# A change to a kernel

A Trainium2 kernel in raw Bass. Each change is traced through the code before it is run; then its result is given, and at the end why.

## The inputs

From the reference program:

~~~python
kernel_name = 'mk_xattn_ffn_d2_seqx_r4_0bff32'
~~~

The reference program's inputs, by name, type and shape:

~~~text
x: float32 [8, 512, 256]
ctx_2048: float32 [8, 1024, 512]
mask_BxS2_ik0: int32 [8, 1024]
L0_xattn_Wq: float32 [256, 1024]
L0_xattn_Wkv: float32 [512, 2048]
L0_xattn_null_kv: float32 [2, 64]
L0_xattn_Wout: float32 [1024, 256]
L0_xattn_ln_scale: float32 [256]
L0_xattn_ln_bias: float32 [256]
L0_ffn_w_gate: float32 [1024, 256]
L0_ffn_w_up: float32 [1024, 256]
L0_ffn_w_down: float32 [256, 1024]
L1_xattn_b: float32 [1]
L1_ffn_w1: float32 [256, 1024]
L1_ffn_b1: float32 [1024]
L1_ffn_w2: float32 [1024, 256]
L1_ffn_b2: float32 [256]
~~~

## The kernel

This version passes the check below. Parts that the changes do not touch are left out, as marked.

~~~python
from contextlib import ExitStack
import numpy as np
import concourse.bass as bass
from concourse import mybir
from concourse.alu_op_type import AluOpType as ALU
F32 = mybir.dt.float32
F32R = mybir.dt.float32r
BF16 = mybir.dt.bfloat16
I32 = mybir.dt.int32
ACT = mybir.ActivationFunctionType
AX_X = mybir.AxisListType.X
P = 128
D = 256
DC = D // P
S = 512
QT = S // P
M = 1024
MT = M // P
C = 512
CC = C // P
SLOT = 1024
HALF = S // 2
def identity(nc, pool, ident, sem):
    nc.gpsimd.memset(ident[:, :], 0.0).then_inc(sem, 1)
    pool.wait_ge(sem, 1)
    nc.gpsimd.affine_select(out=ident[:, :], in_=ident[:, :], compare_op=ALU.not_equal, fill=1.0,
                            base=0, pattern=[[-1, P]], channel_multiplier=1).then_inc(sem, 1)
def alone(eng):
    eng.nop(nofuse=True)
def cross_attention_16(nc, batches, x, ctx, Wq, Wkv, null_kv, Wout, ln_scale, ln_bias, x1):
    HEADS, DH = 16, 64
    INNER = HEADS * DH
    PAIRS = HEADS // 2
    QUADS = PAIRS // 2
    STEPS = 8
# ... lines 36 to 42 stand in the diff
    PER_QUAD = len(EVEN) + len(ODD)
    PER_BATCH = (QUADS - 1) * PER_QUAD + len(EVEN) + len(LAST)
    assert PER_QUAD % 2 == 0 and PER_BATCH % 2 == 0
    class At:
        def __init__(self, b, q, odd, last_quad, final):
            self.b, self.q, self.odd, self.final = b, q, odd, final
            self.last_quad, self.last = last_quad, last_quad and odd == 1
            self.more = not (self.last and final)
            self.par = odd
            self.names = ((LAST if self.more else FINAL) if self.last else ODD) if odd else EVEN
# ... lines 53 to 56 left out
        def slot(self, name):
            n = len(HEAD) + odd_offset(self.odd) + self.names.index(name)
            return n % 2, self.b * (PER_BATCH // 2) + self.q * (PER_QUAD // 2) + n // 2
# ... lines 60 to 66 left out
        def step(self, s):
            return self.b * (PAIRS * STEPS) + self.q * (2 * STEPS) + (self.odd * STEPS + s)
# ... lines 69 to 94 left out
    with ExitStack() as es:
        def sb(name, shape, dt=F32):
            return es.enter_context(nc.sbuf_tensor("a_" + name, shape, dt))
        def sem(name):
            return es.enter_context(nc.semaphore("a_" + name))
        ident = sb("ident", [P, P])
        wout = sb("wout", [P, PAIRS, D])
        lnw = sb("lnw", [P, 2, D])
        null_k = sb("null_k", [P, DH])
        wn_raw = sb("wn_raw", [P, DC, HEADS])
        wn = [sb(f"wn{i}", [P, DC, HEADS], F32R) for i in "hl"]
# ... lines 106 to 108 left out
        wk = [sb(f"wk{i}", [P, CC, P], F32R) for i in "hl"]
        wq = [sb(f"wq{i}", [P, DC * 2, 2, DH], F32R) for i in "hl"]
        wv = [sb(f"wv{i}", [P, CC, 256], F32R) for i in "hl"]
        ctx_in = [sb(f"ctx_in{i}", [P, 2, C]) for i in range(2)]
        cT = [sb(f"cT{i}", [P, CC, M], F32R) for i in "hl"]
        x_in, xn = sb("x_in", [P, QT, D]), sb("xn", [P, QT, D])
        xT = [sb(f"xT{i}", [P, DC, S], F32R) for i in "hl"]
        stats, mv, rstd = ([sb(f"{n}{i}", [P, QT, w]) for i in "xy"] for n, w in (("stats", 6), ("mv", 2), ("rstd", 1)))
# ... lines 117 to 120 left out
        null_all = sb("null_all", [P, QT, HEADS])
# ... lines 122 to 127 left out
        rmat = sb("rmat", [P, 2, 2, 4, DH])
# ... lines 129 to 132 left out
        wq_all, wq_null = [t[:, :, :, :].rearrange("p e k q -> p (e k q)")[:, 0:DC * INNER].rearrange(
            "p (c n) -> p c n", c=DC) for t in pt]
        yn, xo = xn, sb("xo", [P, QT, D])
        slot = [es.enter_context(nc.psum_tensor(f"a_slot{i}", [P, SLOT], F32)) for i in range(2)]
        tb = [es.enter_context(nc.psum_tensor(f"a_tb{i}", [P, 512], F32)) for i in range(2)]
        pv = [es.enter_context(nc.psum_tensor(f"a_pv{i}", [P, 512], F32)) for i in range(2)]
        const_loaded, ident_done, null_done = sem("const_loaded"), sem("ident_done"), sem("null_done")
        null_ready = sem("null_ready")
        x_loaded, ctx_loaded = sem("x_loaded"), [sem(f"ctx_loaded{i}") for i in range(2)]
        wk_loaded, wq_loaded, wv_loaded = sem("wk_loaded"), sem("wq_loaded"), sem("wv_loaded")
        wk_split, wq_split, wv_split = sem("wk_split"), sem("wq_split"), sem("wv_split")
        slot_full, slot_free = [sem(f"slot_full{i}") for i in range(2)], [sem(f"slot_free{i}") for i in range(2)]
        tb_full, tb_free = [sem(f"tb_full{i}") for i in range(2)], [sem(f"tb_free{i}") for i in range(2)]
        hi_done = sem("hi_done")
        xn_done, ln_chain, rstd_done = sem("xn_done"), [sem(f"ln_chain{i}") for i in "xy"], [sem(f"rstd_done{i}") for i in "xy"]
        r_loaded = sem("r_loaded")
        k_hi, k_lo, q_split = sem("k_hi"), sem("k_lo"), sem("q_split")
        max_done, bias_done = sem("max_done"), sem("bias_done")
# ... lines 151 to 158 stand in the diff
        x_dram = x.rearrange("b (t p) d -> b p t d", p=P)
        x1_dram = x1.rearrange("b (t p) d -> b p t d", p=P)
        ctx_dram = ctx.rearrange("b (g t p) c -> b g p t c", p=P, t=2)
        block = es.enter_context(nc.Block())
        @block.sync
        def _(sp):
            for dst, src in ((wout[:, :, :], Wout.rearrange("(j p) d -> p j d", p=P)),
                             (lnw[:, 0, :], ln_scale.partition_broadcast(P)),
                             (lnw[:, 1, :], ln_bias.partition_broadcast(P)),
                             (null_k[:, :], null_kv[0].partition_broadcast(P)),
                             (wq_all, Wq.rearrange("(c p) n -> p c n", p=P)),
                             (null_v[0:DH, :], null_kv[1].rearrange("(d o) -> d o", o=1)),
                             (null_v[DH:P, :], null_kv[1].rearrange("(d o) -> d o", o=1))):
                sp.dma_start(dst, src).then_inc(const_loaded, 16)
# ... lines 173 to 187 left out
            def residual(b):
                if not (isinstance(b, int) and b == 0):
                    sp.wait_ge(x1_ready, b)
                    sp.dma_start(x1_dram[bass.ds(b - 1, 1)].rearrange("o p t d -> (o p) t d"), xo[:, :, :]
                                 ).then_inc(x1_stored, 16)
                    sp.wait_ge(x1_stored, b * 16)
                load_x(xo, b, r_loaded)
# ... lines 195 to 218 left out
            sp.wait_ge(x1_ready, batches)
            sp.dma_start(x1_dram[batches - 1], xo[:, :, :]).then_inc(x1_stored, 16)
            sp.wait_ge(x1_stored, 16 * batches)
        @block.gpsimd
        def _(pool):
# ... lines 224 to 227 left out
            def split(raw, parts, done, count):
                nc.gpsimd.tensor_scalar(parts[0], raw, 1.0, 0.0, ALU.mult, ALU.add).then_inc(done, 1)
                pool.wait_ge(done, count + 1)
                nc.gpsimd.tensor_tensor(parts[1], raw, parts[0].bitcast(F32), ALU.subtract).then_inc(done, 1)
            def split_weights_kq(pair):
# ... lines 233 to 237 left out
                twice = wq_raw[:, :, :].rearrange("p c (e d) -> p (c e) d", e=2).unsqueeze(2).to_broadcast(
                    [P, DC * 2, 2, DH])
# ... lines 240 to 244 left out
            def split_kq(pair, par, k_slot, q_slot):
                pool.wait_ge(slot_free[k_slot[0]], k_slot[1] + 1)
                alone(pool)
                for e in range(2):
                    nc.gpsimd.tensor_scalar(kst[par][e][:, :], k_raw[:, :], 1.0, 0.0, ALU.mult, ALU.add
                                            ).then_inc(k_hi, 1)
                pool.wait_ge(slot_free[q_slot[0]], q_slot[1] + 1)
                alone(pool)
                split(q_raw[:, :, :], [t[:, :, :] for t in qs[par]], q_split, pair * 2)
            def root(i, count):
# ... lines 255 to 260 stand in the diff
            split_weights_v(0)
            split_kq(0, 0, head_slot("K1'"), head_slot("Q'"))
            split_weights_kq(1)
            def body(at):
                if at.last and at.more:
                    root(0, at.b + 1)
                if at.more:
                    split_kq(at.pair(1), 1 - at.par, at.slot("K1'"), at.slot("Q'"))
                if not (at.last_quad and at.final):
                    split_weights_kq(at.pair(2))
                    if not at.odd:
                        i, n = at.slot("V1")
                        pool.wait_ge(slot_full[i], n + 1)
# ... lines 274 to 279 stand in the diff
            def acquire(where):
                i, n = where
                pe.wait_ge(slot_free[i], n)
                return slot[i]
            def three(out, a, b, start, stop):
                nc.tensor.matmul(out, a[0], b[0], start=start, stop=False)
                nc.tensor.matmul(out, a[0], b[1], start=False, stop=False)
                return nc.tensor.matmul(out, a[1], b[0], start=False, stop=stop)
            def context_slot(where, b, g):
                pe.wait_ge(ctx_loaded[g % 2], b * 32 + (g // 2) * 16 + 16)
                out = acquire(where)[:, :].rearrange("p (c t m) -> p c t m", c=CC, t=2)
                for c in range(CC):
                    for t in range(2):
                        mm = nc.tensor.transpose(out[:, c, t, :], ctx_in[g % 2][:, t, c * P:(c + 1) * P], ident[:, :])
                mm.then_inc(slot_full[where[0]], 1)
            def x_slot(where, b):
                pe.wait_ge(xn_done, b + 1)
                out = acquire(where)[:, :].rearrange("p (c t m) -> p c t m", c=DC, t=QT)
                for c in range(DC):
# ... lines 299 to 301 left out
            def keys(where, pair, n):
                if n == 0:
                    pe.wait_ge(wk_split, pair * 2 + 2)
                out = acquire(where)[:, 0:512]
                for c in range(CC):
                    mm = three(out, [w[:, c, :] for w in wk], [t[:, c, n * 512:(n + 1) * 512] for t in cT],
                               c == 0, c == CC - 1)
                mm.then_inc(slot_full[where[0]], 1)
            def queries(where, pair):
                pe.wait_ge(wq_split, pair * 2 + 2)
                out = acquire(where)
                for e in range(2):
                    for c in range(DC):
                        both = [w[:, c * 2 + e, :, :].rearrange("p r d -> p (r d)") for w in wq]
                        mm = three(out[:, e * S:(e + 1) * S], both, [t[:, c, :] for t in xT], c == 0, c == DC - 1)
# ... lines 317 to 327 left out
            def null_scores(where, b):
                pe.wait_ge(slot_free[where[0]], where[1] + 1)
# ... lines 330 to 346 left out
            def transposes(at, s):
                i, n = at.score_slot(s)
                pe.wait_ge(slot_free[i], n + 1)
                for k in range(2):
                    pe.wait_ge(tb_free[k], at.bank0(s) if k == 0 else at.step(s))
# ... lines 352 to 355 left out
            def weighted_values(at, h, quarter):
                if quarter == 0:
                    pe.wait_ge(tb_free[0], at.bank0(4 * h + 3) + 1)
                    pe.wait_ge(tb_free[1], at.step(4 * h + 3) + 1)
                    if h == 0:
                        at_even = at.even()
                        for name in ("V0", "V1"):
                            i, n = at_even.slot(name)
                            pe.wait_ge(slot_free[i], n + 1)
                    pe.wait_ge(norm_done, at.half(0))
                for k in range(2 * quarter, 2 * quarter + 2):
                    for e in range(2):
                        col = at.odd * P + e * DH
                        mm = nc.tensor.matmul(pv[h][e * DH:(e + 1) * DH, 0:HALF], v[:, k, col:col + DH], pt[h][:, e, k, :],
# ... lines 370 to 381 left out
            def output(at):
                where = at.slot("OUT")
                out = acquire(where)
                pe.wait_ge(norm_done, at.half(2))
                for t in range(QT):
                    for j in range(PAIRS):
                        mm = nc.tensor.matmul(out[:, t * D:(t + 1) * D], oT[:, j, t * P:(t + 1) * P], wout[:, j, :],
# ... lines 389 to 391 left out
            for g in range(4):
                context_slot(head_slot(f"C{g}"), 0, g)
            x_slot(head_slot("X"), 0)
            for n in range(2):
                keys(head_slot(f"K{n}'"), 0, n)
            queries(head_slot("Q'"), 0)
            pe.wait_ge(const_loaded, 7 * 16)
            pe.wait_ge(null_done, 4)
            null_scores(head_slot("X"), 0)
            scores(head_slot("S0'"), 0, 0, 0)
            def body(at):
                nxt = at.pair(1)
                for s in range(STEPS):
# ... lines 405 to 417 stand in the diff
                        if s == 2:
                            queries(at.slot("Q'"), nxt)
                    if s >= 4:
                        weighted_values(at, 0, s - 4)
                    transposes(at, s)
                    if s == 7 and not at.last:
                        scores(at.slot("S0'"), nxt, 1 - at.par, 0)
                    if s == 3 and not at.odd:
# ... lines 426 to 431 left out
                if at.last:
                    if at.more:
                        queries(at.slot("Q'"), nxt)
                        null_scores(at.slot("X"), at.b + 1)
                    output(at)
                    if at.more:
                        scores(at.slot("S0'"), nxt, 1 - at.par, 0)
            all_pairs(pe, body)
        @block.scalar
        def _(act):
            def filled(where):
                i, n = where
                act.wait_ge(slot_full[i], n + 1)
                return slot[i]
            def copy_k(where, pair, n):
                src = filled(where)
                if n == 0:
                    act.wait_ge(k_lo, pair * 2)
                    act.wait_ge(k_hi, pair * 2)
                nc.scalar.copy(k_raw[:, n * 512:(n + 1) * 512], src[:, 0:512]).then_inc(slot_free[where[0]], 1)
            def copy_q(where, pair):
                src = filled(where)
                act.wait_ge(q_split, pair * 2)
                nc.scalar.copy(q_raw[:, :, :], src[:, :].rearrange("p (e m) -> p e m", e=2)
                               ).then_inc(slot_free[where[0]], 1)
            def exponent(where, step, s):
                act.wait_ge(bias_done, step + 1)
                src = filled(where)
                nc.scalar.activation(p[s % 2][:, :], src[:, :], ACT.Exp, bias=bias[:, s:s + 1], scale=SCALE,
                                     accum_out=dsum[:, s:s + 1]).then_inc(slot_free[where[0]], 1)
            def store_turned(at, s):
                act.wait_ge(tb_full[0], at.bank0(s) + 1)
                h, t, e = s // 4, (s // 2) % 2, s % 2
                nc.scalar.copy(pt[h][:, e, 0:4, t * P:(t + 1) * P],
# ... lines 466 to 469 left out
            def copy_norm(at, h):
                act.wait_ge(tb_full[0], at.bank0_norm(h) + 1)
                act.wait_ge(norm_done, at.half(h))
                nc.scalar.copy(rb[:, :, :], tb[0][:, :].rearrange("p (w q) -> p w q", w=2)).then_inc(tb_free[0], 1)
            def copy_hi(where, dst, c):
                src = filled(where)[:, :].rearrange("p (c m) -> p c m", c=c)
                nc.scalar.copy(dst, src).then_inc(hi_done, 1)
            for g in range(4):
                copy_hi(head_slot(f"C{g}"), cT[0][:, :, g * 256:(g + 1) * 256], CC)
            copy_hi(head_slot("X"), xT[0][:, :, :], DC)
            for n in range(2):
                copy_k(head_slot(f"K{n}'"), 0, n)
            copy_q(head_slot("Q'"), 0)
            exponent(head_slot("S0'"), 0, 0)
            def body(at):
                nxt = at.pair(1)
                for s in range(STEPS):
# ... lines 487 to 499 stand in the diff
                        if s == 2:
                            copy_q(at.slot("Q'"), nxt)
                    store_turned(at, s)
                    if s == 7:
                        copy_norm(at, 0)
                        if not at.last:
                            exponent(at.slot("S0'"), at.step(8), 0)
                    if s == 3 and not at.odd:
                        for i in range(2):
                            where = at.slot(f"V{i}")
                            nc.scalar.copy(v[:, 4 * i:4 * i + 4, :],
                                           filled(where)[:, :].rearrange("p (t n) -> p t n", t=4)
                                           ).then_inc(slot_free[where[0]], 1)
                    if s == 4:
                        null_exponent(at, 0)
# ... lines 515 to 523 stand in the diff
            def filled(where):
                i, n = where
                dve.wait_ge(slot_full[i], n + 1)
                return slot[i]
            def maximum(where, step, s, par):
                src = filled(where)
                nc.vector.tensor_reduce(negmax[:, s:s + 1], src[:, :], AX_X, ALU.max, negate=True
                                        ).then_inc(max_done, 1)
                dve.wait_ge(max_done, step + 1)
                nc.vector.tensor_scalar(bias[:, s:s + 1], negmax[:, s:s + 1], SCALE, neg_null[par][:, s:s + 1],
                                        ALU.mult, ALU.min).then_inc(bias_done, 1)
            def store_turned(at, s):
                dve.wait_ge(tb_full[1], at.step(s) + 1)
# ... lines 537 to 539 left out
            def key_lo(pair, par, e):
                dve.wait_ge(k_hi, pair * 2 + e + 1)
                own, other = slice(e * DH, (e + 1) * DH), slice((1 - e) * DH, (2 - e) * DH)
                nc.vector.tensor_tensor(kst[par][e][other, :], k_raw[own, :], kst[par][e][own, :].bitcast(F32),
                                        ALU.subtract).then_inc(k_lo, 1)
            def null_scores(b):
                fills = b * BANK0
                dve.wait_ge(tb_full[0], fills + 1)
                nc.vector.tensor_scalar(null_all[:, :, :], tb[0][:, 0:QT * HEADS].rearrange("p (t h) -> p t h", t=QT),
                                        -SCALE, None, ALU.mult).then_inc(tb_free[0], 1)
                dve.wait_ge(tb_free[0], fills + 1)
            def null_of_pair(pair_in_batch, pair, par):
                nc.vector.tensor_copy(neg_null[par][:, :].rearrange("p (t e) -> p t e", e=2),
                                      null_all[:, :, bass.ds(pair_in_batch * 2, 2)]).then_inc(null_ready, 1)
                dve.wait_ge(null_ready, pair + 1)
            def null_shift(at, h):
                c = slice(4 * h, 4 * h + 4)
                dve.wait_ge(bias_done, at.step(4 * h + 3) + 1)
                nc.vector.tensor_tensor(zb[:, c], bias[:, c], neg_null[at.par][:, c], ALU.subtract).then_inc(z_done, 1)
            def denominators(at, h):
# ... lines 560 to 563 left out
                dve.wait_ge(slot_free[i], k + 1)
                nc.vector.tensor_tensor(den[:, c], dsum[:, c], p0[:, c], ALU.add).then_inc(den_done, 1)
                dve.wait_ge(den_done, n + 1)
                nc.vector.reciprocal(rden[:, c], den[:, c]).then_inc(r_done, 1)
            def repeat_norms(at, h):
                c = slice(4 * h, 4 * h + 4)
                dve.wait_ge(r_done, at.half(h) * 3 + 1)
                r64 = rden[:, c].unsqueeze(2).to_broadcast([P, 4, DH])
                nc.vector.tensor_copy(rmat[:, h, 0, :, :], r64).then_inc(r_done, 1)
                nc.vector.tensor_tensor(rmat[:, h, 1, :, :], p0[:, c].unsqueeze(2).to_broadcast([P, 4, DH]), r64,
                                        ALU.mult).then_inc(r_done, 1)
            def normalise(at, h):
# ... lines 576 to 578 left out
                nc.vector.tensor_tensor(tmp[:, :], pv[h][:, 0:HALF], rb[:, 0, :], ALU.mult).then_inc(tmp_done, 1)
# ... lines 580 to 583 left out
                nc.vector.scalar_tensor_tensor(out=dst, in0=rb[:, 1, :], scalar=null_v[:, 0:1], in1=tmp[:, :],
                                               op0=ALU.mult, op1=ALU.add).then_inc(norm_done, 1)
            def statistics(i, srcs, eps, b):
                for t in range(QT):
                    nc.vector.bn_stats(stats[i][:, t, :], srcs[t]).then_inc(ln_chain[i], 1)
                dve.wait_ge(ln_chain[i], b * (2 * QT) + QT)
                alone(dve)
                for t in range(QT):
                    nc.vector.bn_aggr(mv[i][:, t, :], stats[i][:, t, :]).then_inc(ln_chain[i], 1)
                dve.wait_ge(ln_chain[i], b * (2 * QT) + 2 * QT)
                nc.vector.tensor_scalar(mv[i][:, :, 1:2], mv[i][:, :, 1:2], eps, None, ALU.add
                                        ).then_inc(rstd_done[i], 1)
            def x_statistics(b):
                dve.wait_ge(x_loaded, b * 16 + 16)
                statistics(0, [x_in[:, t, :] for t in range(QT)], 1e-5, b)
            def normalise_x(b):
                dve.wait_ge(rstd_done[0], b * 2 + 2)
                if not (isinstance(b, int) and b <= 1):
                    dve.wait_ge(x1_ready, b - 1)
                for t in range(QT):
                    ins = nc.vector.tensor_scalar(xn[:, t, :], x_in[:, t, :], mv[0][:, t, 0:1], rstd[0][:, t, :],
                                                  ALU.subtract, ALU.mult)
                ins.then_inc(xn_done, 1)
            def write_lo(where, b, g):
                parts = [t[:, :, g * 256:(g + 1) * 256] for t in cT] if g < 4 else [t[:, :, :] for t in xT]
                src = filled(where)[:, :].rearrange("p (c m) -> p c m", c=CC if g < 4 else DC)
# ... lines 610 to 648 stand in the diff
                write_lo(head_slot(f"C{g}" if g < 4 else "X"), 0, g)
            for e in range(2):
                key_lo(0, 0, e)
            null_scores(0)
            null_of_pair(0, 0, 0)
            maximum(head_slot("S0'"), 0, 0, 0)
            def body(at):
                nxt = at.pair(1)
                for s in range(STEPS):
# ... lines 658 to 678 stand in the diff
                            null_of_pair(at.q * 2 + (at.odd + 1), nxt, 1 - at.par)
                    if s == 5:
                        denominators(at, 0)
                    if s == 6:
                        repeat_norms(at, 0)
                        null_shift(at, 1)
                    if s == 7:
                        if not at.last:
                            maximum(at.slot("S0'"), at.step(8), 0, 1 - at.par)
                        denominators(at, 1)
                        repeat_norms(at, 1)
                        normalise(at, 0)
# ... lines 691 to 704 stand in the diff
    FC = F // P
    ROUND = 1.5 * 2.0 ** 23
    TAIL = 3
    with ExitStack() as es:
        def sb(name, shape, dt=F32):
            return es.enter_context(nc.sbuf_tensor("b_" + name, shape, dt))
        def sem(name):
            return es.enter_context(nc.semaphore("b_" + name))
# ... lines 713 to 717 left out
        x_in = [sb(f"x_in{i}", [P, QT, D]) for i in range(2)]
        xn, xr = sb("xn", [P, QT, D]), sb("xr", [P, QT, D])
        xq, xqT = sb("xq", [P, QT, D], BF16), sb("xqT", [P, QT, D], BF16)
        stats, mv, rstd, half = sb("stats", [P, QT, 6]), sb("mv", [P, QT, 2]), sb("rstd", [P, QT, 1]), sb("half", [P, QT, 1])
# ... lines 722 to 729 left out
        xo = [sb(f"xo{i}", [P, QT, D]) for i in range(2)]
# ... lines 731 to 759 left out
        def _(pool):
# ... lines 761 to 765 left out
            with pool.Fori(0, batches // 2) as k:
                for i in range(2):
                    b = k * 2 + i
                    pool.wait_ge(stats_done, b + 1)
                    nc.gpsimd.tensor_tensor(rstd[:, :, 0:1], mv[:, :, 1:2], half[:, :, :], ALU.pow).then_inc(rstd_done, 1)
# ... lines 771 to 833 left out
        def _(act):
            for i, (rows, cols) in enumerate(BLOCKS):
                for part in range(2):
                    act.wait_ge(wT_full, 2 * i + part + 1)
                    nc.scalar.copy(wT[i][:, part * F:(part + 1) * F], hT[:, :]).then_inc(wT_done, 1)
            with act.Fori(0, batches // 2) as k:
                for i in range(2):
                    b = k * 2 + i
                    act.wait_ge(xT_full, b + 1)
                    nc.scalar.copy(xqT[:, :, :].rearrange("p t d -> p (t d)"), xT[:, :]).then_inc(xqT_done, 1)
                    for n in range(QT + 2):
# ... lines 845 to 853 left out
                        if n >= 2:
                            m = n - 2
                            act.wait_ge(hT_full, b * QT + (m + 1))
                            nc.scalar.copy(hqT[m % 2][:, :], hT[:, :]).then_inc(hqT_done, 1)
# ... lines 858 to 861 left out
        def _(dve):
# ... lines 863 to 872 left out
            for i in range(3):
                w = raw[i][:, :]
                nc.vector.tensor_scalar(w, w, wscale[:, i:i + 1], 1.0, ALU.mult, ALU.min).then_inc(wchain, 1)
                dve.wait_ge(wchain, 3 + 2 * i)
                nc.vector.tensor_scalar(w, w, -1.0, ROUND, ALU.max, ALU.add).then_inc(wchain, 1)
                dve.wait_ge(wchain, 4 + 2 * i)
                nc.vector.tensor_scalar(wq[i][:, :], w, -ROUND, None, ALU.add).then_inc(wq_done, 1)
            def quantise_x(b, i, base):
                x = x_in[i]
                done = [0]
                def link(ins):
                    done[0] += 1
                    ins.then_inc(chain, 1)
                def linked():
                    dve.wait_ge(chain, base + done[0])
# ... lines 888 to 894 left out
                nc.vector.tensor_scalar(mv[:, :, 1:2], mv[:, :, 1:2], 1e-5, None, ALU.add).then_inc(stats_done, 1)
# ... lines 896 to 915 left out
                nc.vector.tensor_scalar(xq[:, :, :], xr[:, :, :], -ROUND, None, ALU.add).then_inc(xq_done, 1)
                assert done[0] == LINKS
            LINKS = 3 * QT + 6 + QT + 1
            def product(b, n):
                dve.wait_ge(silu_done, b * QT + (n + 1))
                nc.vector.scalar_tensor_tensor(out=h[n % 2][:, :], in0=up[:, :], scalar=uscale[:, n:n + 1],
                                               in1=sg[n % 2][:, :], op0=ALU.mult, op1=ALU.mult).then_inc(h_done, 1)
                dve.wait_ge(h_done, b * QT + (n + 1))
                base = (b * QT + n) * 4
# ... lines 925 to 927 left out
                dve.wait_ge(hchain, base + 1)
                nc.vector.tensor_scalar(hmax[:, c], hmax[:, c], 1e-5, None, ALU.max).then_inc(hchain, 1)
                dve.wait_ge(hchain, base + 2)
                nc.vector.reciprocal(hinv[:, c], hmax[:, c]).then_inc(hchain, 1)
                dve.wait_ge(hchain, base + 3)
                nc.vector.tensor_scalar(dscale[:, c], hmax[:, c], wmean[:, 2:3], 1.0 / 127.0, ALU.mult, ALU.mult
                                        ).then_inc(hchain, 1)
                nc.vector.tensor_scalar(hscale[:, c], hinv[:, c], 127.0, None, ALU.mult).then_inc(hmax_done, 1)
# ... lines 936 to 939 left out
            def add_back(b, i, n):
                dve.wait_ge(down_full, b * QT + (n + 1))
                dve.wait_ge(hmax_done, b * QT + (n + 1))
                nc.vector.scalar_tensor_tensor(out=xo[i][:, n, :], in0=down[n % 2][:, 0:D], scalar=dscale[:, n:n + 1],
                                               in1=x_in[i][:, n, :], op0=ALU.mult, op1=ALU.add).then_inc(out_done, 1)
# ... lines 945 to 957 left out
def cross_attention_8(nc, batches, x2, ctx, mask, b_logit, x3):
    HEADS, DH = 8, 32
    GH = 4
    GROUPS = HEADS // GH
# ... lines 962 to 974 left out
    class Group:
# ... lines 976 to 982 left out
        def slot(self, name):
            n = len(OPEN) + self.fills.index(name)
            return n % 2, self.index * (len(FILLS) // 2) + n // 2
# ... lines 986 to 992 left out
        def step(self, s):
            return self.index * STEPS + s
# ... lines 995 to 1022 left out
    with ExitStack() as es:
        def sb(name, shape, dt=F32):
            return es.enter_context(nc.sbuf_tensor("c_" + name, shape, dt))
        def sem(name):
            return es.enter_context(nc.semaphore("c_" + name))
# ... lines 1028 to 1033 left out
        stats, mv, rstd = sb("stats", [P, QT, 6]), sb("mv", [P, QT, 2]), sb("rstd", [P, QT, 1])
# ... lines 1035 to 1044 left out
        slot = [es.enter_context(nc.psum_tensor(f"c_slot{i}", [P, SLOT], F32)) for i in range(2)]
# ... lines 1046 to 1048 left out
        k_loaded, v_loaded, r_loaded = ([sem(f"{n}_loaded{g}") for g in range(GROUPS)] for n in "kvr")
        slot_full, slot_free = [sem(f"slot_full{i}") for i in range(2)], [sem(f"slot_free{i}") for i in range(2)]
# ... lines 1051 to 1064 left out
        def _(sp):
# ... lines 1066 to 1081 left out
            sp.dma_start(x_out[0][:, :, :], of(xg_dram, 0, 0)).then_inc(r_loaded[0], 16)
            def body(gr):
# ... lines 1084 to 1097 left out
                if not gr.last:
                    wait(sp, stored[ng], (before + 1) * 16)
                    sp.dma_start(x_out[ng][:, :, :], of(xg_dram, nb, ng)).then_inc(r_loaded[ng], 16)
# ... lines 1101 to 1105 left out
        def _(pool):
# ... lines 1107 to 1109 left out
            nc.gpsimd.tensor_scalar(identr[:, :], ident[:, :], 1.0, 0.0, ALU.mult, ALU.add).then_inc(const_done, 1)
            def root(b):
                pool.wait_ge(stats_done, b + 1)
                nc.gpsimd.tensor_tensor(rstd[:, :, 0:1], mv[:, :, 1:2], half[:, :, :], ALU.pow).then_inc(rstd_done, 1)
# ... lines 1114 to 1117 left out
            def split_keys(b, g, group):
# ... lines 1119 to 1122 left out
                nc.gpsimd.tensor_scalar(kn[:, :, 0:2, :], raw, 1.0, 0.0, ALU.mult, ALU.add).then_inc(kn_done, 1)
# ... lines 1124 to 1126 left out
            def split_queries(b, g, group):
                pool.wait_ge(xn_done, b + 1)
                alone(pool)
                for t in range(QT):
# ... lines 1131 to 1133 left out
                    nc.gpsimd.tensor_scalar(hi, raw, 1.0, 0.0, ALU.mult, ALU.add).then_inc(qn_done, 1)
                    pool.wait_ge(qn_done, group * (2 * QT) + (2 * t + 1))
                    nc.gpsimd.tensor_tensor(lo, raw, hi.bitcast(F32), ALU.subtract).then_inc(qn_done, 1)
# ... lines 1137 to 1154 left out
        def _(pe):
            def acquire(where):
                wait(pe, slot_free[where[0]], where[1])
# ... lines 1158 to 1175 left out
            def scores(where, g, s, operands=()):
                for i, n in operands:
                    pe.wait_ge(slot_free[i], n + 1)
# ... lines 1179 to 1184 left out
            def transposes(gr, s):
                pe.wait_ge(exp_done, gr.step(s) + 1)
                for k in range(2):
                    wait(pe, tb_free[k], gr.step(s))
# ... lines 1189 to 1239 left out
        def _(act):
            def copy_out(where, dst, n):
                act.wait_ge(slot_full[where[0]], where[1] + 1)
                nc.scalar.copy(dst, slot[where[0]][:, 0:n].bitcast(F32R)).then_inc(slot_free[where[0]], 1)
            def exponent(where, index, g, s):
                act.wait_ge(slot_free[where[0]], where[1] + 1)
                wait(act, tb_full[1], index * STEPS + (s - 1))
                if s % US == 0:
                    wait(act, rden_done, index * 2 + (s // US - 3))
                nc.scalar.activation(p[s % 2][:, :], masked[s % 2][:, :], ACT.Exp, bias=shift[:, s % 4:s % 4 + 1],
                                     scale=-1.0, accum_out=dsum[:, g, s // GH, s % GH:s % GH + 1]
                                     ).then_inc(exp_done, 1)
            def store_turned(gr, s):
                act.wait_ge(tb_full[0], gr.step(s) + 1)
# ... lines 1254 to 1256 left out
            def copy_sums(b, g, h, unit):
                act.wait_ge(pv_done, unit + 1)
                wait(act, pv_turned, unit)
                nc.scalar.copy(pvs[:, :], pv[h][:, 0, :]).then_inc(pv_copied, 1)
# ... lines 1261 to 1285 left out
        def _(dve):
            LINKS = 2 * QT
            def statistics(b):
                dve.wait_ge(x_loaded, b * 16 + 16)
                for t in range(QT):
                    nc.vector.bn_stats(stats[:, t, :], x_in[:, t, :]).then_inc(chain, 1)
                dve.wait_ge(chain, b * LINKS + QT)
                alone(dve)
                for t in range(QT):
                    nc.vector.bn_aggr(mv[:, t, :], stats[:, t, :]).then_inc(chain, 1)
                dve.wait_ge(chain, b * LINKS + 2 * QT)
                nc.vector.tensor_scalar(mv[:, :, 1:2], mv[:, :, 1:2], 1e-5, float(DH), ALU.add, ALU.mult
                                        ).then_inc(stats_done, 1)
            def normalise_x(b):
                dve.wait_ge(rstd_done, b * 2 + 2)
                wait(dve, qn_done, b * (GROUPS * 2 * QT))
                for t in range(QT):
                    ins = nc.vector.tensor_scalar(xn[:, t, :], x_in[:, t, :], mv[:, t, 0:1], rstd[:, t, :],
                                                  ALU.subtract, ALU.mult)
                ins.then_inc(xn_done, 1)
# ... lines 1306 to 1313 left out
            def minimum(where, index, s):
# ... lines 1315 to 1317 left out
                nc.vector.tensor_tensor_reduce(masked[s % 2][:, :], slot[where[0]][:, :], penalty[:, :], 1.0, BIG,
                                               ALU.add, ALU.min, shift[:, s % 4:s % 4 + 1]
                                               ).then_inc(slot_free[where[0]], 1)
            def store_turned(gr, s):
                dve.wait_ge(tb_full[1], gr.step(s) + 1)
# ... lines 1323 to 1325 left out
            def output(b, g, h, unit):
# ... lines 1327 to 1333 left out
                nc.vector.tensor_tensor(o[:, :, :].rearrange("p t (e d) -> p (t e) d", e=GH),
                                        pv[h][:, 1, :].rearrange("p (n d) -> p n d", d=DH),
                                        rden[:, g, tiles, :].rearrange("p t e -> p (t e)").unsqueeze(2).to_broadcast(
                                            [P, 2 * GH, DH]), ALU.mult).then_inc(scaled, 1)
                dve.wait_ge(scaled, unit + 1)
                dve.wait_ge(r_loaded[g], b * 16 + 16)
# ... lines 1340 to 1348 left out
            def body(gr):
                for s in range(STEPS):
                    if s + AHEAD < STEPS:
                        minimum(gr.score_slot(s + AHEAD), gr.index, s + AHEAD)
                    elif not gr.last:
                        if s + AHEAD == STEPS and gr.next_g == 0:
                            i, n = gr.score_slot(STEPS - 1)
                            dve.wait_ge(slot_free[i], n + 1)
# ... lines 1357 to 1370 left out
def gelu_ffn(nc, batches, x3, w1, b1, w2, b2, out):
# ... lines 1372 to 1379 left out
    with ExitStack() as es:
        def sb(name, shape, dt=F32):
            return es.enter_context(nc.sbuf_tensor("d_" + name, shape, dt))
        def sem(name):
            return es.enter_context(nc.semaphore("d_" + name))
# ... lines 1385 to 1389 left out
        x_in, xo = ([sb(f"{n}{i}", [P, QT, D]) for i in range(2)] for n in ("x_in", "xo"))
        xn = sb("xn", [P, QT, D])
        stats, mv, rstd = sb("stats", [P, QT, 6]), sb("mv", [P, QT, 2]), sb("rstd", [P, QT, 1])
# ... lines 1393 to 1411 left out
        def _(sp):
# ... lines 1413 to 1420 left out
            def body(k, i, last, final):
                b = k * 2 + i
                sp.wait_ge(y_done, b * QT + QT)
                sp.dma_start(of(out_dram, b), xo[i][:, :, :]).then_inc(stored[i], 16)
# ... lines 1425 to 1430 left out
        def _(pool):
# ... lines 1432 to 1434 left out
            def root(b):
                pool.wait_ge(stats_done, b + 1)
                nc.gpsimd.tensor_tensor(rstd[:, :, 0:1], mv[:, :, 1:2], half[:, :, :], ALU.pow).then_inc(rstd_done, 1)
            def add_b2(b, i):
                pool.wait_ge(xn_done, b + 1)
                nc.gpsimd.tensor_tensor(x_in[i][:, :, :], x_in[i][:, :, :], b2_all[:, :].unsqueeze(1).to_broadcast(
                    [P, QT, D]), ALU.add).then_inc(b2_added, 1)
            root(0)
            pool.wait_ge(w_loaded[0], 16)
            nc.gpsimd.tensor_scalar(w1s[0][:, :, :], w1_raw[:, :, :], 1.0, 0.0, ALU.mult, ALU.add).then_inc(w1_split, 1)
            pool.wait_ge(w_loaded[1], 16)
            nc.gpsimd.tensor_scalar(w2s[0][:, :, :], w2_raw[:, :, :], 1.0, 0.0, ALU.mult, ALU.add).then_inc(w2_split, 1)
# ... lines 1447 to 1461 left out
        def _(pe):
# ... lines 1463 to 1475 left out
            def hidden(b, m):
                pe.wait_ge(gelu_done, b * FC + max(m - 1, 0))
                products(h_psum[m % 2][:, :], [([w[:, c, m * P:(m + 1) * P] for w in w1s], [t[:, c, :] for t in xT])
                                               for c in range(DC)]).then_inc(h_full, 1)
# ... lines 1480 to 1499 left out
        def _(act):
            def x_high(b):
                act.wait_ge(x_turned, b + 1)
                nc.scalar.copy(xT[0][:, :, :], x_psum[:, :].rearrange("p (c m) -> p c m", c=DC)).then_inc(x_hi, 1)
# ... lines 1504 to 1516 left out
        def _(dve):
            def statistics(b, i, loads):
                dve.wait_ge(x_loaded[i], loads * 16)
                for t in range(QT):
                    nc.vector.bn_stats(stats[:, t, :], x_in[i][:, t, :]).then_inc(chain, 1)
                dve.wait_ge(chain, b * (2 * QT) + QT)
                alone(dve)
                for t in range(QT):
                    nc.vector.bn_aggr(mv[:, t, :], stats[:, t, :]).then_inc(chain, 1)
                dve.wait_ge(chain, b * (2 * QT) + 2 * QT)
                nc.vector.tensor_scalar(mv[:, :, 1:2], mv[:, :, 1:2], 1e-5, None, ALU.add).then_inc(stats_done, 1)
            def normalise(b, i):
                dve.wait_ge(rstd_done, b + 1)
                for t in range(QT):
                    ins = nc.vector.tensor_scalar(xn[:, t, :], x_in[i][:, t, :], mv[:, t, 0:1], rstd[:, t, :],
                                                  ALU.subtract, ALU.mult)
                ins.then_inc(xn_done, 1)
            def x_low(b):
                dve.wait_ge(x_hi, b + 1)
                nc.vector.tensor_tensor(xT[1][:, :, :], x_psum[:, :].rearrange("p (c m) -> p c m", c=DC),
                                        xT[0][:, :, :].bitcast(F32), ALU.subtract).then_inc(x_lo, 1)
# ... lines 1538 to 1588 left out
~~~

## The check

Each version is built for the chip and then run in the instruction-level simulator with its race detector on. The run must end, and the outputs must be finite and agree with the reference within bounds. A version can fail by a data race, a semaphore race, a deadlock, NaN or inf, wrong values, a read of memory that it has not written, or a refusal by the build. The simulator fills memory that was never written with NaN and refuses most reads of bytes that still belong to an earlier tile.

## Change 1, to the kernel above

~~~diff
--- before.py
+++ after.py
@@ -36,7 +36,7 @@
     SCALE = DH ** -0.5
     EVEN = ["S1", "K0'", "S2", "K1'", "S3", "Q'", "S4", "V0", "V1", "S5", "S6", "S7", "S0'"]
     ODD = ["S1", "K0'", "S2", "K1'", "S3", "Q'", "S4", "S5", "S6", "S7", "S0'"]
-    LAST = ["S1", "C0", "C1", "S2", "C2", "C3", "S3", "X", "S4", "K0'", "S5", "K1'", "S6", "S7", "Q'", "OUT", "S0'"]
+    LAST = ["S1", "C0", "S2", "C1", "S3", "C2", "S4", "C3", "S5", "X", "S6", "K0'", "S7", "K1'", "Q'", "OUT", "S0'"]
     FINAL = [n for n in LAST if n[0] == "S" and n != "S0'"] + ["OUT"]
     HEAD = ["C0", "C1", "C2", "C3", "X", "K0'", "K1'", "Q'", "S0'"]
     BANK0 = PAIRS * (STEPS + 2) + 1
@@ -151,8 +151,7 @@
         null_scored = sem("null_scored")
         z_done, p0_done, den_done, r_done = sem("z_done"), sem("p0_done"), sem("den_done"), sem("r_done")
         pv_done, tmp_done, norm_done = sem("pv_done"), sem("tmp_done"), sem("norm_done")
-        y_chain, x1_ready, x1_stored = sem("y_chain"), sem("x1_ready"), sem("x1_stored")
-        Y_CHAIN = QT + 1
+        yn_done, y_chain, x1_ready, x1_stored = sem("yn_done"), sem("y_chain"), sem("x1_ready"), sem("x1_stored")
         wk_dram = Wkv[:, 0:INNER].rearrange("(c p) n -> p c n", p=P)
         wv_dram = Wkv[:, INNER:2 * INNER].rearrange("(c p) n -> p c n", p=P)
         wq_dram = Wq.rearrange("(c p) n -> p c n", p=P)
@@ -255,6 +254,16 @@
                 pool.wait_ge(rstd_done[i], count * 2 + 1)
                 nc.gpsimd.tensor_tensor(rstd[i][:, :, 0:1], mv[i][:, :, 1:2], epsc[:, :, 2:3], ALU.pow
                                         ).then_inc(rstd_done[i], 1)
+            def finish_x1(b):
+                pool.wait_ge(yn_done, b + 1)
+                nc.gpsimd.tensor_tensor(yn[:, :, :], yn[:, :, :], lnw[:, 0:1, :].to_broadcast([P, QT, D]), ALU.mult
+                                        ).then_inc(y_chain, 1)
+                pool.wait_ge(y_chain, b * 2 + 1)
+                nc.gpsimd.tensor_tensor(yn[:, :, :], yn[:, :, :], lnw[:, 1:2, :].to_broadcast([P, QT, D]), ALU.add
+                                        ).then_inc(y_chain, 1)
+                pool.wait_ge(y_chain, b * 2 + 2)
+                pool.wait_ge(r_loaded, b * 16 + 16)
+                nc.gpsimd.tensor_tensor(xo[:, :, :], yn[:, :, :], xo[:, :, :], ALU.add).then_inc(x1_ready, 1)
             pool.wait_ge(ident_done, 5)
             split_weights_kq(0)
             root(0, 0)
@@ -274,6 +283,7 @@
                         split_weights_v(at.next_quad()[1])
                 if at.last:
                     root(1, at.b)
+                    finish_x1(at.b)
             all_pairs(pool, body)
         @block.tensor
         def _(pe):
@@ -405,13 +415,12 @@
                     if s < 7:
                         scores(at.slot(f"S{s + 1}"), None, at.par, s + 1)
                     if at.last and at.more:
-                        if s < 2:
-                            for g in (2 * s, 2 * s + 1):
-                                context_slot(at.slot(f"C{g}"), at.b + 1, g)
-                        if s == 2:
+                        if s < 4:
+                            context_slot(at.slot(f"C{s}"), at.b + 1, s)
+                        if s == 4:
                             x_slot(at.slot("X"), at.b + 1)
-                        if s in (3, 4):
-                            keys(at.slot(f"K{s - 3}'"), nxt, s - 3)
+                        if s in (5, 6):
+                            keys(at.slot(f"K{s - 5}'"), nxt, s - 5)
                     elif at.more:
                         if s < 2:
                             keys(at.slot(f"K{s}'"), nxt, s)
@@ -487,13 +496,12 @@
                     if s < 7:
                         exponent(at.slot(f"S{s + 1}"), at.step(s + 1), s + 1)
                     if at.last and at.more:
-                        if s < 2:
-                            for g in (2 * s, 2 * s + 1):
-                                copy_hi(at.slot(f"C{g}"), cT[0][:, :, g * 256:(g + 1) * 256], CC)
-                        if s == 2:
+                        if s < 4:
+                            copy_hi(at.slot(f"C{s}"), cT[0][:, :, s * 256:(s + 1) * 256], CC)
+                        if s == 4:
                             copy_hi(at.slot("X"), xT[0][:, :, :], DC)
-                        if s in (3, 4):
-                            copy_k(at.slot(f"K{s - 3}'"), nxt, s - 3)
+                        if s in (5, 6):
+                            copy_k(at.slot(f"K{s - 5}'"), nxt, s - 5)
                     elif at.more:
                         if s < 2:
                             copy_k(at.slot(f"K{s}'"), nxt, s)
@@ -515,9 +523,14 @@
                     if s == 6:
                         null_exponent(at, 1)
                 copy_norm(at, 1)
-                if at.last and at.more:
-                    copy_q(at.slot("Q'"), nxt)
-                    exponent(at.slot("S0'"), at.step(8), 0)
+                if at.last:
+                    if at.more:
+                        copy_q(at.slot("Q'"), nxt)
+                    where = at.slot("OUT")
+                    nc.scalar.copy(yn[:, :, :], filled(where)[:, :].rearrange("p (t d) -> p t d", t=QT)
+                                   ).then_inc(slot_free[where[0]], 1)
+                    if at.more:
+                        exponent(at.slot("S0'"), at.step(8), 0)
             all_pairs(act, body)
         @block.vector
         def _(dve):
@@ -610,39 +623,15 @@
                 dve.wait_ge(hi_done, b * 5 + (g + 1))
                 nc.vector.tensor_tensor(parts[1], src, parts[0].bitcast(F32), ALU.subtract
                                         ).then_inc(slot_free[where[0]], 1)
-            def scale_y(at):
-                where = at.slot("OUT")
-                y = slot[where[0]]
+            def normalise_y(at):
+                i, n = at.slot("OUT")
+                dve.wait_ge(slot_free[i], n + 1)
+                statistics(1, [yn[:, t, :] for t in range(QT)], 1e-6, at.b)
                 dve.wait_ge(rstd_done[1], at.b * 2 + 2)
                 for t in range(QT):
-                    nc.vector.tensor_scalar(yn[:, t, :], y[:, t * D:(t + 1) * D], mv[1][:, t, 0:1], rstd[1][:, t, :],
-                                            ALU.subtract, ALU.mult).then_inc(
-                        slot_free[where[0]] if t == QT - 1 else y_chain, 1)
-                dve.wait_ge(slot_free[where[0]], where[1] + 1)
-            def finish_x1(b):
-                base = b * Y_CHAIN
-                nc.vector.tensor_tensor(yn[:, :, :], yn[:, :, :], lnw[:, 0:1, :].to_broadcast([P, QT, D]), ALU.mult
-                                        ).then_inc(y_chain, 1)
-                dve.wait_ge(y_chain, base + QT)
-                nc.vector.tensor_tensor(yn[:, :, :], yn[:, :, :], lnw[:, 1:2, :].to_broadcast([P, QT, D]), ALU.add
-                                        ).then_inc(y_chain, 1)
-                dve.wait_ge(y_chain, base + QT + 1)
-                dve.wait_ge(r_loaded, b * 16 + 16)
-                nc.vector.tensor_tensor(xo[:, :, :], yn[:, :, :], xo[:, :, :], ALU.add).then_inc(x1_ready, 1)
-            dve.wait_ge(const_loaded, 7 * 16)
-            nc.vector.tensor_tensor(wq_null.rearrange("p c (h d) -> p (c h) d", h=HEADS),
-                                    wq_all.rearrange("p c (h d) -> p (c h) d", h=HEADS),
-                                    null_k[:, :].unsqueeze(1).to_broadcast([P, DC * HEADS, DH]), ALU.mult
-                                    ).then_inc(null_done, 1)
-            dve.wait_ge(null_done, 1)
-            nc.vector.tensor_reduce(wn_raw[:, :, :].rearrange("p c h -> p (c h)"),
-                                    wq_null.rearrange("p c (h d) -> p (c h) d", h=HEADS), AX_X, ALU.add
-                                    ).then_inc(null_done, 1)
-            dve.wait_ge(null_done, 2)
-            nc.vector.tensor_copy(wn[0][:, :, :], wn_raw[:, :, :]).then_inc(null_done, 1)
-            dve.wait_ge(null_done, 3)
-            nc.vector.tensor_tensor(wn[1][:, :, :], wn_raw[:, :, :], wn[0][:, :, :].bitcast(F32), ALU.subtract
-                                    ).then_inc(null_done, 1)
+                    ins = nc.vector.tensor_scalar(yn[:, t, :], yn[:, t, :], mv[1][:, t, 0:1], rstd[1][:, t, :],
+                                                  ALU.subtract, ALU.mult)
+                ins.then_inc(yn_done, 1)
             x_statistics(0)
             normalise_x(0)
             for g in range(5):
@@ -658,21 +647,18 @@
                     if s < 7:
                         maximum(at.slot(f"S{s + 1}"), at.step(s + 1), s + 1, at.par)
                     if at.last and at.more:
-                        if s < 2:
-                            for g in (2 * s, 2 * s + 1):
-                                write_lo(at.slot(f"C{g}"), at.b + 1, g)
-                        if s == 2:
+                        if s < 4:
+                            write_lo(at.slot(f"C{s}"), at.b + 1, s)
+                        if s == 4:
                             write_lo(at.slot("X"), at.b + 1, 4)
                     store_turned(at, s)
                     if at.last and at.more:
                         if s == 0:
                             x_statistics(at.b + 1)
-                        if s == 1:
+                        if s == 2:
                             normalise_x(at.b + 1)
-                    if s in (2, 3) and not at.last:
-                        key_lo(nxt, 1 - at.par, s - 2)
-                    if s in (5, 6) and at.last and at.more:
-                        key_lo(nxt, 1 - at.par, s - 5)
+                    if s in (4, 5) and not at.last:
+                        key_lo(nxt, 1 - at.par, s - 4)
                     if s == 3:
                         null_shift(at, 0)
                         if not at.last:
@@ -691,14 +677,12 @@
                 normalise(at, 1)
                 if at.last:
                     if at.more:
+                        for e in range(2):
+                            key_lo(nxt, 1 - at.par, e)
                         null_scores(at.b + 1)
                         null_of_pair(0, nxt, 1 - at.par)
-                    y = filled(at.slot("OUT"))
-                    statistics(1, [y[:, t * D:(t + 1) * D] for t in range(QT)], 1e-6, at.b)
-                    if at.more:
                         maximum(at.slot("S0'"), at.step(8), 0, 1 - at.par)
-                    scale_y(at)
-                    finish_x1(at.b)
+                    normalise_y(at)
             all_pairs(dve, body)
 def ternary_ffn(nc, batches, x1, w_gate, w_up, w_down, x2):
     F = 1024
~~~

### Trace

1. The diff, in its order.
 - `LAST` is reordered; 17 names before and after. It fixes which `slot[0]`/`slot[1]` and which fill each name uses.
 - The semaphore `yn_done` is added; the constant `Y_CHAIN` goes.
 - Pool gains `finish_x1` (touches `yn`, `lnw`, `xo`, `y_chain`, `r_loaded`, `x1_ready`) and calls it after `root(1, at.b)`.
 - PE and ACT: in the last pair C0 to C3 fall at s = 0..3, X at 4, K' at 5 and 6.
 - ACT: at the end of a last pair it copies OUT from PSUM to `yn` and increments `slot_free`.
 - DVE: `scale_y` and `finish_x1` are removed and `normalise_y` is added. The same hunk removes the start-up block from `dve.wait_ge(const_loaded, 7 * 16)` to the write of `wn[1]`.
 - DVE body: `write_lo`, `normalise_x` and `key_lo` move to other steps; the tail is reordered.

2. `LAST` order against each engine's order. PE issues S(s+1) and then C0, C1, C2, C3, X, K0', K1' at s = 0..6, which gives S1 C0 S2 C1 S3 C2 S4 C3 S5 X S6 K0' S7 K1', then Q', OUT, S0'. That is the list. With `n % 2`, the S names share one slot and the C, X, K names the other. S2 needs S1 freed by `exponent`; C1 needs C0 freed by `write_lo`, which DVE now issues at s = 0. ACT and DVE consume in the same order. `FINAL` keeps S1 to S7 in order, then OUT. The order is consistent.

3. `yn = xn`. Does the ACT copy into `yn` overwrite `xn` while PE still transposes it? `x_slot` increments `slot_full` on its last transpose, and ACT's `copy_hi` for X waits on that fill at s = 4, earlier on ACT's own queue. The new copy comes after, behind `filled(where)` for OUT. In the other direction, `normalise_x(at.b + 1)` overwrites `xn` at s = 2 after `dve.wait_ge(x1_ready, b - 1)`. With at.b = 1 that asks for x1_ready >= 1, which pool's `finish_x1(0)` raises after its reads of `yn`. With at.b = 0 no earlier `yn` user exists. Closed by those waits.

4. `normalise_y`. DVE waits `slot_free[i]` at n + 1, the increment on the ACT copy. `statistics(1, ...)` raises `rstd_done[1]` to 2b + 1, `root(1, b)` to 2b + 2, and then `tensor_scalar` writes `yn` in place. The increment sits on the last of four; in-order completion is what pool relies on, and the Trainium skill's PSUM page calls the VectorE queue strict FIFO. Pool then waits `yn_done` b + 1.

5. Counts of `y_chain` on pool: two increments per batch, waits at 2b + 1 and 2b + 2. Batch 0: 1, 2; batch 1: 3, 4. The operands are SBUF tensors (`yn`, `lnw`, `xo`), none in PSUM, so GpSimd may take them. SP sends `xo` only after `x1_ready` and reloads it under `r_loaded`, and pool waits `b * 16 + 16`. The counts agree.
 Pool reads `lnw` in place of DVE; the load is counted in `const_loaded`. PE's `pe.wait_ge(const_loaded, 7 * 16)` stands before the first pair, and `yn_done` descends from PE's output, so the load is ordered before the read.

6. Tail cycle question: can ACT, PE, DVE and pool block one another in the new last pair? PE: queries, null_scores, output, scores S0'. ACT: copy_q, copy of OUT, exponent S0'. DVE: key_lo twice, null_scores, null_of_pair, maximum S0', then normalise_y. S0' takes Q's slot, freed by ACT's `copy_q`. `key_lo` needs `k_hi`, which pool raises after ACT's `copy_k` of K1' and before its Q' wait. ACT's OUT copy needs only PE. `exponent` needs `bias_done`, which DVE raises before it waits on OUT. No cycle is visible in the printed lines; parts of `null_scores` and of the PE tail are left out.

7. `key_lo` at s = 4, 5 in other pairs: `kst[1 - par]` is used by S0' of the next pair, issued at s = 7. ACT's `copy_k` of the following pair waits `k_lo` at `pair * 2`. Two increments per pair remain, so the later place only delays.

8. The removed start-up block. Which waits and writes go with it? It held four increments of `null_done`: on the product into `wq_null`, on the `tensor_reduce` into `wn_raw`, on the `tensor_copy` into `wn[0]` and on the subtract into `wn[1]`. It also held the DVE waits at 1, 2 and 3. The passing waits of 1, 2 and 3 between consecutive increments make it likely that the count came from these four alone: another increment that could land before those waits could have let them pass early.
 The diff's added lines hold no `null_done` and no write of `wn`, `wn_raw` or `wq_null`. DVE now goes from the definition of `normalise_y` straight to `x_statistics(0)`.

9. Who still waits? PE's head is unchanged: `pe.wait_ge(const_loaded, 7 * 16)`, `pe.wait_ge(null_done, 4)`, `null_scores(head_slot("X"), 0)`, `scores(head_slot("S0'"), 0, 0, 0)`. With `null_done` at 0, PE stops after `queries(head_slot("Q'"), 0)`.
 The rest follows. DVE finishes its five `write_lo` calls and two `key_lo` calls, then `null_scores(0)` waits `tb_full[0]` at 1, which PE's null scores would raise. ACT waits in `exponent(head_slot("S0'"), 0, 0)` on `bias_done` 1, which comes from DVE's `maximum`. SP waits for `x1_ready`. Pool cannot go past work that needs later fills. No engine can raise `null_done`, so the stop is permanent on every schedule.

10. Could another failure precede the stop? `wn` is never written, but its reader, PE's null scores, lies behind the wait that never passes, so no unwritten read happens. The loss of DVE's `const_loaded` wait exposes no constant read in the head: `x_statistics` has its own `x_loaded` wait, and the head's `write_lo`, `key_lo` and `normalise_x` use other buffers. Everything else that PE, ACT and pool issue in the head is unchanged, so no new race is seen there.

11. Weighing. The OUT move through ACT, DVE and pool is ordered by its semaphores, and the reordered `LAST` matches all engines. The deletion of the null-key block is certain: `pe.wait_ge(null_done, 4)` loses all its increments in the head of the first phase. The forecast is a hang, met before any output is made; the version otherwise carries a full set of real work and is no stub.

Verdict before the run: it deadlocks (chance of passing: 2 in 100).

### Result

The version deadlocked.

~~~text
DeadlockException: Deadlock detected!
simulate(): machine quiescent with 7 timeline(s) still parked — deadlock:
  The program has branches, so an instruction said to be still to come may never run.
  Core 0: PE is stuck at I-1050 (EventSemaphore, just before kernel.py:295): a_null_done (Sem102) is 0 and must be >= 4. Nothing found on this core adds to it.
  Core 0: SP is stuck at I-83 (DMACopy, kernel.py:181): a_wk_split (Sem110) is 4 and must be >= 6. PL I-402 (TensorScalarPtr, kernel.py:228) would add 1, but comes 7 instructions after I-392, where PL is stuck; 23 more instructions would add to it.
  Core 0: DVE is stuck at I-7255 (TensorScalarPtr, kernel.py:561): a_tb_full0 (Sem117) is 0 and must be >= 1. PE I-1074 (Matmult, kernel.py:297) would add 1, but comes 24 instructions after I-1050, where PE is stuck; 142 more instructions would add to it.
  Core 0: ACT is stuck at I-5791 (EventSemaphore, just before kernel.py:469): a_bias_done (Sem132) is 0 and must be >= 1. DVE I-7262 (TensorScalarPtr, kernel.py:546) would add 1, but comes 4 instructions after I-7255, where DVE is stuck; 111 more instructions would add to it.
  Core 0: PL is stuck at I-392 (EventSemaphore, just before kernel.py:248): a_slot_free0 (Sem115) is 4 and must be >= 7. ACT I-5792 (Activation, kernel.py:469) would add 1, but comes 1 instruction after I-5791, where ACT is stuck; 88 more instructions would add to it.
~~~

## Trying a fix

Steps 8 and 9 hold: PE is stuck with `a_null_done` at 0 against 4, and nothing on the core adds to it. A repair can supply the four increments with the writes of `wn` ahead of DVE's `x_statistics(0)`, where the deleted start-up block stood.

~~~diff
--- before.py
+++ after.py
@@ -633,4 +633,18 @@
                                                   ALU.subtract, ALU.mult)
                 ins.then_inc(yn_done, 1)
+            dve.wait_ge(const_loaded, 7 * 16)
+            nc.vector.tensor_tensor(wq_null.rearrange("p c (h d) -> p (c h) d", h=HEADS),
+                                    wq_all.rearrange("p c (h d) -> p (c h) d", h=HEADS),
+                                    null_k[:, :].unsqueeze(1).to_broadcast([P, DC * HEADS, DH]), ALU.mult
+                                    ).then_inc(null_done, 1)
+            dve.wait_ge(null_done, 1)
+            nc.vector.tensor_reduce(wn_raw[:, :, :].rearrange("p c h -> p (c h)"),
+                                    wq_null.rearrange("p c (h d) -> p (c h) d", h=HEADS), AX_X, ALU.add
+                                    ).then_inc(null_done, 1)
+            dve.wait_ge(null_done, 2)
+            nc.vector.tensor_copy(wn[0][:, :, :], wn_raw[:, :, :]).then_inc(null_done, 1)
+            dve.wait_ge(null_done, 3)
+            nc.vector.tensor_tensor(wn[1][:, :, :], wn_raw[:, :, :], wn[0][:, :, :].bitcast(F32), ALU.subtract
+                                    ).then_inc(null_done, 1)
             x_statistics(0)
             normalise_x(0)
~~~

The restored block raises `null_done` to 4 after `wn` is written, so PE's null scores can run and DVE, ACT, pool and SP follow. It adds no buffer and changes no other count. The remaining risk is a fault hidden behind the stop: the new `yn` path through ACT, DVE and pool, or a left-out wait that relied on the old order in the last pair. The printed counts agree, so a pass is likely. Chance of passing: 88 in 100.

The patched version passed the check.

The pass confirms that the four increments and the writes of `wn` were what was missing, and in the simulator it also clears the `yn` path that the forecast left open; the patched version was not run on a chip. The patch cures the fault. It puts back only the start-up lines that the change deleted and gives up no part of the reordering or of the OUT move. No other place to mend shows in the printed lines.

## Why change 1 failed

The deciding rule is in the code and the message: a wait for at least a count needs increments that can reach it. Before the change, DVE's start-up block supplied all four for PE's `pe.wait_ge(null_done, 4)`, and its own waits at 1, 2 and 3 ordered the writes behind them. A chip would hang too (not run): the Trainium skill's hang page names unsatisfiable semaphore waits as a usual cause.

The trace in hindsight. Steps 8 and 9 decided it: four increments removed, none added, PE's wait for 4 kept.

Step 9 is false in "SP waits for `x1_ready`": SP is parked earlier, at I-83, on `a_wk_split`, 4 of the 6 needed.

Steps 6 and 8 reasoned past left-out lines. The message closes step 8, since it found nothing that adds to the count. The patched version's pass settles step 6's cycle question, and the reordered `LAST` and the OUT path through ACT, DVE and Pool, for the simulator. Step 4 leaned on a strict FIFO queue for the single increment on the last of four `tensor_scalar`; the PSUM page gives queue order there, so completion on a chip stays open (not run). No second fault showed.

To carry over. When a change removes lines, list each semaphore that the removed lines increment and check that every wait still left for it, here PE's `null_done` 4, can be met.
